# A change to a kernel

A Trainium2 kernel in Tile. Each change is traced through the code before it is run; then its result is given, and at the end why.

## The inputs

From the reference program:

~~~python
kernel_name = 'mk_adaln_d1_jaxref_r4_69b49a'
~~~

The reference program's inputs, by name, type and shape:

~~~text
L0_attn_out: float32 [4, 2048, 256]
L0_attn_Ww: float32 [256, 256]
L0_attn_Wr: float32 [256, 256]
L0_attn_decay: float32 [4]
L0_attn_log_alpha: float32 [4]
L0_ffn_w1_w: float32 [1024, 256]
L0_ffn_w1_s: float32 [1024]
L0_ffn_w2_w: float32 [1024, 256]
L0_ffn_w2_s: float32 [1024]
L0_ffn_h1_w: float32 [1024, 1024]
L0_ffn_h1_s: float32 [1024]
L0_ffn_h2_w: float32 [1024, 1024]
L0_ffn_h2_s: float32 [1024]
L0_ffn_w3_w: float32 [256, 1024]
L0_ffn_w3_s: float32 [256]
L0_c: float32 [4, 256]
L0_wmod: float32 [256, 1536]
~~~

## The kernel

This version passes the check below. Parts that the changes do not touch are left out, as marked.

~~~python
from contextlib import ExitStack, contextmanager
import numpy as np
import concourse.bass as bass
import concourse.tile as tile
from concourse import mybir
from concourse._compat import with_exitstack
F32 = mybir.dt.float32
FR = mybir.dt.float32r
BF = mybir.dt.bfloat16
U16 = mybir.dt.uint16
I32 = mybir.dt.int32
AF = mybir.ActivationFunctionType
ALU = mybir.AluOpType
AX = mybir.AxisListType
PSUM = bass.MemoryType.PSUM
DRAM = bass.MemoryType.DRAM
P = 128
C = 64
K = 32
IDENT = 0
KEPT = 128
DIFF, STRICT, PROW, TAIL = (KEPT + n for n in (0, 64, 128, 192))
NCONST = KEPT + 193
def constants():
    i = np.arange(P)
    t = (i % C)[:, None]
    col = np.arange(C)[None, :]
    out = np.zeros((P, NCONST), np.float32)
    out[:, IDENT:IDENT + P] = np.eye(P)
    out[:, DIFF:DIFF + C] = np.maximum(col - t, 0)
    out[:, STRICT:STRICT + C] = col > t
    out[:, PROW:PROW + C] = np.arange(C)
    out[:, TAIL] = C - 1 - i % C
    return out
def over(ap, dim, n):
    shape = list(ap.shape)
    shape.insert(dim, n)
    return ap.unsqueeze(dim).to_broadcast(shape)
class Engine:
    def __init__(self, eng):
        self.eng, self.last = eng, None
    def __getattr__(self, name):
        make = getattr(self.eng, name)
        def call(*args, **kwargs):
            made = make(*args, **kwargs)
            self.last = made.ins
            return made
        return call
@with_exitstack
def adaln_block_kernel(ctx: ExitStack, tc: tile.TileContext, x_in, ww, wr, decay, log_alpha, w1, w2, h1, h2, w3, scol,
                       s3, c_t, wmod, consts, out):
    nc = tc.nc
    B, T, D = x_in.shape
    H = decay.shape[0]
    HID = w1.shape[1]
    NK, NH = D // P, HID // P
    NS = T // C
    NP = NS // 2
    N = 2 * B * C
    EPS = 1e-5
    pe, dve, act, pool, sp = (Engine(e) for e in (nc.tensor, nc.vector, nc.scalar, nc.gpsimd, nc.sync))
    engines = (pe, dve, act, pool, sp)
    @contextmanager
    def stage():
        with ExitStack() as stack:
            for e in engines:
                if e.last is not None:
                    stack.enter_context(tc.issue_after(e.last))
            yield
    cp = ctx.enter_context(tc.tile_pool(name="const", bufs=1))
    ps2 = ctx.enter_context(tc.tile_pool(name="ps2", bufs=2, space=PSUM))
    ps1 = ctx.enter_context(tc.tile_pool(name="ps1", bufs=1, space=PSUM))
    pf = ctx.enter_context(tc.tile_pool(name="pf", bufs=3, space=PSUM))
    dp = ctx.enter_context(tc.tile_pool(name="dram", bufs=1, space=DRAM))
    kept = cp.tile([P, KEPT], F32, name="kept")
    ident = kept[:, IDENT:IDENT + P]
    wwT = cp.tile([P, NK, D], F32, name="wwT")
    wrT = cp.tile([P, 2, NK, D], F32, name="wrT")
    sc = cp.tile([P, 4, NH], F32, name="sc")
    LT = cp.tile([P, 4, C], F32, name="LT")
    NLT = cp.tile([P, 4, C], F32, name="NLT")
    gpT = cp.tile([P, 2, C], F32, name="gpT")
    gtail = cp.tile([P, H], F32, name="gtail")
    gC = cp.tile([P, 2], F32, name="gC")
    mod = cp.tile([P, 6, 2, D], F32, name="mod")
    half = cp.tile([P, 8], F32, name="half")
    SA, CA, GA, SB, CB, GB = range(6)
    fw1 = cp.tile([P, NK, HID], FR, name="fw1")
    fw2 = cp.tile([P, NK, HID], FR, name="fw2")
    fw3 = cp.tile([P, NH, D], FR, name="fw3")
    flag = cp.tile([1, 1], I32, name="flag")
    ys = [cp.tile([P, 2, D], F32, name=f"y{n}") for n in range(6)]
    rks = [cp.tile([P, 2, D], F32, name=f"rk{n}") for n in range(2)]
    keys = [cp.tile([P, 2, 2, 2, C + 1], F32, name=f"keys{n}") for n in range(2)]
    vs = [cp.tile([P, 2, D], F32, name=f"v{n}") for n in range(2)]
    rkgs = [cp.tile([P, 2, 2, 2, C], F32, name=f"rkg{n}") for n in range(2)]
    xn0 = rkgs[0].rearrange("q p n b t -> q (p n b t)").rearrange("q (n d) -> q n d", n=2)
    wkgs = [cp.tile([P, 2, D], F32, name=f"wkg{n}") for n in range(2)]
    hid = cp.tile([P, 2, D], F32, name="hid")
    IT = cp.tile([P, 2, 8, C], F32, name="IT")
    E = cp.tile([P, 2, 8, C], F32, name="E")
    S = cp.tile([P, 2, 4, C], F32, name="S")
    U = cp.tile([P, K, K], F32, name="U")
    Z = cp.tile([P, 16, K], F32, name="Z")
    Dm = cp.tile([P, 2, 8, K], F32, name="Dm")
    firsts = xn0, Dm.rearrange("q s u i -> q (s u i)").rearrange("q (n d) -> q n d", n=2)
    d1 = dp.tile([4, 2, 8, K, K], F32, name="d1")
    d2 = dp.tile([K, 4, 2, 8, K], F32, name="d2")
    fhs = [dp.tile([NH, P, NH, P], F32, name=f"fh{n}") for n in range(2)]
    dve.memset(half, -0.5)
    pool.memset(keys[0], 0.0)
    pool.memset(S, 0.0)
    pool.memset(wkgs[0], 0.0)
    ap = ctx.enter_context(tc.tile_pool(name="att", bufs=1))
    st = ctx.enter_context(tc.tile_pool(name="stats", bufs=2))
    def move(out, in_):
        sp.dma_start(out=out, in_=in_)
    def heads(t):
        return t.rearrange("q n (a d) -> q (n a) d", d=C)
    def load(s):
        for b in range(2):
            move(out=ys[s % 6][C * b:C * b + C], in_=x_in[b::2, s * C:(s + 1) * C, :].rearrange("q t d -> t q d"))
    def moments(s, tag="bs"):
        x = ys[s % 6]
        mv = st.tile([P, 2, 2], F32, tag="mv" + tag, name="mv", bufs=2)
        for n in range(2):
            bs = st.tile([P, 6], F32, tag="bs", name="bs")
            dve.bn_stats(bs, x[:, n, :])
            dve.bn_aggr(mv[:, n, :], bs)
        rs = st.tile([P, 2], F32, tag="rs" + tag, name="rs", bufs=2)
        dve.tensor_scalar(rs, mv[:, :, 1], EPS, None, ALU.add)
        pool.tensor_tensor(rs, rs, half[:, 0:2], ALU.pow)
        return mv, rs
    def modulated(to, s, got, shift, scale):
        x, (mv, rs) = ys[s % 6], got
        for n in range(2):
            dve.scalar_tensor_tensor(to[:, n, :], x[:, n, :], mv[:, n, 0:1], mod[:, scale, n, :], ALU.subtract, ALU.mult)
        for n in range(2):
            dve.scalar_tensor_tensor(to[:, n, :], to[:, n, :], rs[:, n:n + 1], mod[:, shift, n, :], ALU.mult, ALU.add)
    def local_hidden(s, hid, got):
        modulated(hid, s, got, SA, CA)
    def local_squares(hid):
        sq = ap.tile([P, 2, D], F32, tag="xn", name="sq")
        act.activation(sq, hid, AF.Square)
        return sq
    def local_sizes(sq):
        rn = st.tile([P, 8], F32, tag="rn", name="rn")
        dve.tensor_reduce(rn, heads(sq), AX.X, ALU.add)
        dve.tensor_scalar(rn, rn, 1e-24, None, ALU.max)
        pool.tensor_tensor(rn, rn, half, ALU.pow)
        return rn
    def local_units(s, hid, rn):
        pool.tensor_tensor(heads(rks[s % 2]), heads(hid), over(rn, 2, C), ALU.mult)
    def local_residual(s, hid):
        x = ys[s % 6]
        t = ap.tile([P, 2, D], F32, tag="tmp", name="gh")
        pool.tensor_tensor(t, hid, mod[:, GA], ALU.mult)
        pool.tensor_tensor(x, x, t, ALU.add)
    def local_keys(s, hid):
        key, rk = keys[s % 2], rks[s % 2]
        tp = ps2.tile([P, 2, 2, 2, P], F32, tag="a2", name="tp")
        for a, src in enumerate((hid, rk)):
            for p in range(2):
                for n in range(2):
                    pe.transpose(tp[:, a, p, n, :], src[:, n, p * P:(p + 1) * P], ident)
        k4, old = (t.rearrange("q p n b t -> q (p n b) t") for t in (key, keys[1 - s % 2]))
        if s > 0:
            act.copy(k4[:, :, 0:1], old[:, :, C:C + 1])
        act.copy(k4[:, :, 1:C + 1], tp[:, 1].rearrange("q p n (b t) -> q (p n b) t", t=C))
        hT = ap.tile([P, 2, 2, P], F32, tag="hT", name="hT")
        act.copy(hT[:, :, 0, :], tp[:, 0, :, 0, :])
        act.copy(hT[:, :, 1, :].rearrange("q p (b t) -> q p b t", t=C)[:, :, ::-1, :],
                 tp[:, 0, :, 1, :].rearrange("q p (b t) -> q p b t", t=C))
        return hT
    def local_reads(s):
        pool.tensor_tensor(rkgs[s % 2].rearrange("q p n b t -> q p (n b) t"),
                           keys[s % 2].rearrange("q p n b t -> q p (n b) t")[:, :, :, 1:C + 1], over(gpT, 2, 4), ALU.mult)
    def local_shift(s):
        rk, wkg = rks[s % 2], wkgs[s % 2]
        for b in range(2):
            if s > 0:
                move(out=wkg[C * b:C * b + 1], in_=rks[1 - s % 2][C * b + C - 1:C * b + C])
            move(out=wkg[C * b + 1:C * b + C], in_=rk[C * b:C * b + C - 1])
    def local_writes(s):
        w4 = wkgs[s % 2].rearrange("q n (a d) -> q n a d", d=C)
        pool.tensor_tensor(w4, w4, over(over(gtail, 1, 2), 3, C), ALU.mult)
    def local_values(s, hT):
        vp = ps1.tile([P, 2, D], F32, tag="a1", name="vp")
        for n in range(2):
            for k in range(NK):
                pe.matmul(vp[:, n, :], lhsT=hT[:, k, n, :], rhs=wwT[:, k, :], start=k == 0, stop=k == NK - 1)
        act.copy(vs[s % 2], vp)
    def local_grams(s, now=True):
        i, key = s % 2, keys[s % 2]
        G = ps2.tile([P, 2, 2, 256], F32, tag="a2", name="G")
# ... lines 196 to 203 left out
        def mask(m):
            to, at_, by = ((E, 0, NLT), (IT, 1, LT))[m]
            dve.tensor_tensor(to[:, i].rearrange("q (a n) t -> q a n t", n=2), g4[:, :, :, at_:at_ + C], over(by, 2, 2),
                              ALU.mult)
        if now:
            mask(0)
            mask(1)
        return mask
    def local_begin():
        for b in range(2):
            for k in range(2):
                r = slice(C * b + K * k, C * b + K * k + K)
                move(out=d1[2 * b + k].rearrange("s u j i -> j (s u) i"),
                     in_=E.rearrange("q s u i -> q (s u) i")[r, :, K * k:K * k + K])
        for g in range(2):
            move(out=U[C * g:C * g + C], in_=d1.rearrange("x s u j i -> (x s u) j i"))
        pool.memset(Z, 0.0)
        diag = Z.rearrange("q c i -> q (c i)")
        for g in range(2):
            pool.memset(diag[C * g:C * g + C, g::K + 2], 1.0)
    def local_inverse(j):
        n, w = j // 2 + 1, K - 1 - j
        t = ap.tile([P, 16, K], F32, tag="zt", name="zt")
        dve.tensor_tensor(t[:, 0:n, 0:w], Z[:, 0:n, j:j + 1].to_broadcast([P, n, w]), over(U[:, j, j + 1:K], 1, n),
                          ALU.mult)
        dve.tensor_tensor(Z[:, 0:n, j + 1:K], Z[:, 0:n, j + 1:K], t[:, 0:n, 0:w], ALU.add)
    def local_blocks():
        dst = d2.rearrange("(c g) x s u i -> g (x s u) c i", g=2)
        for g in range(2):
            move(out=dst[g], in_=Z[C * g:C * g + C])
        E4 = E.rearrange("q s (a n) i -> q (s a) n i", n=2)
        for b in range(2):
            for k in range(2):
                for n in range(2):
                    r = slice(C * (b ^ n) + K * k, C * (b ^ n) + K * k + K)
                    move(out=E4[r, :, n, K * k:K * k + K],
                         in_=d2[:, 2 * b + k].rearrange("j s (a n) i -> j (s a) n i", n=2)[:, :, n, :])
    def local_diagonal():
        E4, D4 = (t.rearrange("q s (a n) i -> q (s a) n i", n=2) for t in (E, Dm))
        dve.transpose(D4[:, :, 0, :], E4[:, :, 0, 0:K])
        for b in range(2):
            dve.transpose(D4[C * b:C * b + K, :, 1, :], E4[C * (1 - b):C * (1 - b) + K, :, 1, 0:K])
    def local_merge1():
        yp = ps2.tile([P, 2, 512], F32, tag="a2", name="yp")
        for i in range(2):
            for u in range(8):
                for b in range(2):
                    a, e, n, m = C * b, C * (b ^ u % 2), u % 2, (4 * i + u // 2) * K
                    pe.matmul(yp[e + K:e + C, n, m:m + K], lhsT=E[a:a + K, i, u, K:C], rhs=Dm[a:a + K, i, u, :],
                              start=True, stop=True)
        Y = ap.tile([P, 2, 8, K], F32, tag="zt", name="Y")
        for b in range(2):
            r = slice(C * b + K, C * b + C)
            act.copy(Y.rearrange("q s (a n) i -> q n (s a) i", n=2)[r],
                     yp[r, :, 0:8 * K].rearrange("q n (a i) -> q n a i", i=K))
        return Y
    def local_merge2(Y):
        ep = ps1.tile([P, 2, 8, K], F32, tag="a1", name="ep")
        for i in range(2):
            for u in range(8):
                for b in range(2):
                    a = C * b
                    pe.matmul(ep[a:a + K, i, u, :], lhsT=Y[a + K:a + C, i, u, :], rhs=E[a + K:a + C, i, u, K:C],
                              start=True, stop=True)
        for b in range(2):
            r = slice(C * b, C * b + K)
            act.copy(E[r, :, :, K:C], ep[r])
    UNITS = [(p, n, h, b) for p in range(2) for n in range(2) for h in range(2) for b in range(2)]
    BY_NH = [(p, n, h, b) for p in range(2) for b in range(2) for n in range(2) for h in range(2)]
    BY_NB = [(p, n, h, b) for p in range(2) for h in range(2) for n in range(2) for b in (1, 0)]
    def at(p, h):
        return slice(P * p + C * h, P * p + C * h + C)
    def rec_state(s):
        key, rkg, v = keys[s % 2], rkgs[s % 2], vs[s % 2]
        R = ps2.tile([P, 2, 512], F32, tag="a2", name="R")
        O = ps2.tile([P, 2, 512], F32, tag="a2", name="O")
        for p, n, h, b in UNITS:
            r, m = slice(C * h, C * h + C), (2 * n + p) * C
            e = C * (b ^ n)
            pe.matmul(R[e:e + C, h, m:m + C], lhsT=key[r, p, n, b, 0:C], rhs=S[r, b, 2 * p + n, :], start=True, stop=True)
        for p, n, h, b in BY_NH:
            r, o, m = slice(C * h, C * h + C), C * (h ^ n), (2 * p + b) * C
            pe.matmul(O[o:o + C, n, m:m + C], lhsT=S[r, b, 2 * p + n, :], rhs=rkg[r, p, n, b, :], start=True, stop=True)
        by = "q n (p h e) -> q h (n p) e"
        dve.tensor_tensor(v.rearrange(by, p=2, h=2), v.rearrange(by, p=2, h=2),
                          R[:, :, 0:256].rearrange("q h (m e) -> q h m e", e=C), ALU.subtract)
        oT = ap.tile([P, 4, 2, C], F32, tag="oT", name="oT", bufs=2)
        act.copy(oT.rearrange("q (p n) b t -> q n p (b t)", n=2), O[:, :, 0:256].rearrange("q n (p c) -> q n p c", p=2))
        return oT
    def rec_values(s):
        v = vs[s % 2]
        V = ps2.tile([P, 2, 512], F32, tag="a2", name="V")
        for p, n, h, b in BY_NB:
            q, e, u = slice(C * b, C * b + C), C * (b ^ n), 4 * h + 2 * p + n
            pe.matmul(V[q, n, at(p, h)], lhsT=E[e:e + C, s % 2, u, :], rhs=v[e:e + C, n, at(p, h)], start=True, stop=True)
        vn = ap.tile([P, 2, D], F32, tag="vn", name="vn")
        act.copy(vn, V[:, :, 0:D])
        return vn
    def rec_update(s, vn, oT):
        wkg = wkgs[s % 2]
        new = ps2.tile([P, 2, 2, 256], F32, tag="a2", name="new")
        OI, SS = new[:, :, 0, :], new[:, :, 1, :]
# ... lines 306 to 312 left out
        for p in range(2):
            m = slice(2 * p, 2 * p + 2)
            dve.scalar_tensor_tensor(S[:, :, m, :].rearrange("q b m e -> q b (m e)"),
                                     S[:, :, m, :].rearrange("q b m e -> q b (m e)"), gC[:, p:p + 1],
                                     SS[:, :, p * P:(p + 1) * P], ALU.mult, ALU.add)
        new4 = OI.rearrange("q b (m t) -> q m b t", t=C)
        if oT is None:
            oT = ap.tile([P, 4, 2, C], F32, tag="oT", name="oT", bufs=2)
# ... lines 321 to 324 left out
    def rec_out(s, oT):
        ap_ = ps1.tile([P, 2, D], F32, tag="a1", name="ap_")
        for n in range(2):
            for p in range(2):
                pe.matmul(ap_[:, n, :], lhsT=oT[:, 2 * p + n].rearrange("q b t -> q (b t)"), rhs=wrT[:, n, p, :],
                          start=p == 0, stop=p == 1)
        return ap_
    def rec_gain(s, ap_, eng=pool):
        y = ys[s % 6]
        t = ap.tile([P, 2, D], F32, tag="ga", name="ga")
        dve.tensor_tensor(t, ap_, mod[:, GA], ALU.mult)
        eng.tensor_tensor(y, y, t, ALU.add)
    def split(to, a, eng=None):
        act.copy(to[0], a)
        (eng or dve).tensor_tensor(to[1], a, to[0].bitcast(F32), ALU.subtract)
    def ffn_norm(s, got, xn=None):
        xn = ap.tile([P, 2, D], F32, tag="xn", name="xn") if xn is None else xn
        modulated(xn, s, got, SB, CB)
        return xn
    def ffn_turn(s, xn, hs, exact):
        tp = ps1.tile([P, NK, 2, P], F32, tag="a1", name="tpf")
        for k in range(NK):
            for n in range(2):
                pe.transpose(tp[:, k, n, :], xn[:, n, k * P:(k + 1) * P], ident)
        half_ = slice(s % 2 * B * C, (s % 2 + 1) * B * C)
        tp = tp.rearrange("q k n t -> q k (n t)")
        if exact:
            split([hs[:, :, 0, half_], hs[:, :, 1, half_]], tp)
        else:
            act.copy(hs[:, :, 0, half_], tp)
    class Ffn:
        GATED, GELU, LAST = 16, 64, 8
        UNITS = GATED + GELU + LAST
        def __init__(self, g, hs, fp, exact):
            self.g, self.a, self.fp, self.exact = g, hs, fp, exact
            self.parts = 2 if exact else 1
            self.next, self.new, self.coming, self.todo, self.lower, self.at = None, [], [], None, [], 0
        def run(self):
            for n, _ in enumerate(self.fractions()):
                while self.lower and self.lower[0][0] <= n:
                    self.lower.pop(0)[1]()
                self.at = n + 1
                yield
        def fractions(self):
            for o in range(NH):
                yield from self.gated(o)
            for layer in range(2):
                for o in range(NH):
                    yield from self.hidden(layer, o)
            yield from self.last()
        def cost(self, n):
            if n < self.GATED:
                got = (0.75, 0.7 if n == self.GATED - 1 else 0) if n % 2 else (0, 1.3)
            elif n < self.GATED + self.GELU:
                got = (0.75 if n % 4 == 1 else 0, 1.8 if n % 4 == 3 else 0)
            else:
                got = (0.75 if n == self.GATED + self.GELU + 1 or n >= self.UNITS - 3 and n % 2 else 0, 0)
            return 0.92, *got
        def boundary(self, n):
            left = -(n + 1 - self.GATED) % 32
            return 0.92 * left if n >= self.GATED - 4 and 0 < left < 4 else None
        def ring(self, k):
            return self.fp.tile([P, k, P], FR if self.exact else F32, tag="w", name="w", bufs=3)
        def fetch(self, src, o):
            t = self.ring(src.shape[0] // P)
            nc.sync.dma_start(out=t, in_=src[:, o:o + P].rearrange("(k p) o -> p k o", p=P))
            return t
        def acts(self, o):
            if o == 0:
                self.next = self.fp.tile([P, NH, self.parts, N], FR if self.exact else F32, tag="act", name="act")
            to = self.next[:, o, 0, :]
            if self.exact:
                to = self.fp.tile([P, N], F32, tag="raw", name="raw", bufs=4)
            return to
        def done(self, o, to, eng=dve, wait=0):
            if self.exact:
                high, low = (self.next[:, o, n, :] for n in range(2))
                act.copy(high, to)
                self.lower.append((self.at + wait, lambda: eng.tensor_tensor(low, to, high.bitcast(F32), ALU.subtract)))
            if o == NH - 1:
                self.a = self.next
        def product(self, ps, w, units):
            count = w.shape[1] * self.parts
            for m in range(count):
                k, i = divmod(m, self.parts)
                pe.matmul(ps, lhsT=w[:, k, :], rhs=self.a[:, k, i, :], start=m == 0, stop=m == count - 1)
                if (m + 1) * units % count == 0 and m < count - 1:
                    yield
        def gated(self, o):
            pair = []
            for w, src in ((fw1, w1), (fw2, w2)):
                ps = pf.tile([P, N], F32, tag="f", name="ps1")
                w = w[:, :, o * P:o * P + P] if self.exact else self.fetch(src, o * P)
                yield from self.product(ps, w, 1)
                pair.append(ps)
                if len(pair) == 1:
                    to = self.acts(o)
                    act.activation(to, ps, AF.Silu, scale=sc[:, 0, o:o + 1])
                    if self.todo:
                        self.done(*self.todo)
                    yield
            dve.scalar_tensor_tensor(to, pair[1], sc[:, 1, o:o + 1], to, ALU.mult, ALU.mult)
            self.todo = o, to, pool
            if o == NH - 1:
                self.done(o, to, wait=2)
# ... lines 430 to 432 left out
        def stream(self, m):
            if self.exact and m < 2 * NH:
                w = self.ring(NH)
                self.coming.append(w)
                act.dma_start(out=w.bitcast(F32), in_=fhs[m // NH][m % NH])
        def hidden(self, layer, o):
            ps = pf.tile([P, N], F32, tag="f", name="ps2")
            w = self.coming.pop(0) if self.exact else self.fetch((h1, h2)[layer], o * P)
            yield from self.product(ps, w, 4)
            to = self.acts(o)
            act.activation(to, ps, AF.Gelu, scale=sc[:, 2 + layer, o:o + 1])
            self.done(o, to, wait=2)
            self.stream(layer * NH + o + 3)
            yield
        def last(self):
            ps = [pf.tile([P, 2, D], F32, tag="f", name="ps3") for i in range(2)]
            most, count = (NH - 1) * self.parts, NH * self.parts
            def some(i, n, ms):
                at_ = slice((2 * i + n) * P, (2 * i + n + 1) * P)
                for d in (0,) if self.exact else range(0, D, P):
                    w = fw3 if self.exact else self.fetch(w3, d)
                    for m in ms if self.exact else range(count):
                        k, j = divmod(m, self.parts)
                        pe.matmul(ps[i][:, n, d:d + w.shape[2]], lhsT=self.a[:, k, j, at_], rhs=w[:, k, :],
                                  start=m == 0, stop=m == count - 1)
            for i in range(2):
                if self.exact:
                    some(i, 0, range(most))
                yield
                yield
            for i in range(2):
                some(i, 0, range(most, count))
                some(i, 1, range(count))
                t = ap.tile([P, 2, D], F32, tag="gb", name="gb")
                dve.tensor_tensor(t, ps[i], mod[:, GB], ALU.mult)
                self.new.append((2 * self.g + i, t))
                if self.g == NP - 1:
                    self.store(dve)
                yield
                yield
        def store(self, eng):
            s, t = self.new.pop(0)
            y = ys[s % 6]
            eng.tensor_tensor(y, y, t, ALU.add)
            for b in range(2):
                rows = out[b::2, s * C:(s + 1) * C, :].rearrange("q t d -> t q d")
                move(out=rows, in_=y[C * b:C * b + C])
    with tc.tile_pool(name="setup", bufs=1) as su:
        wmv = wmod.rearrange("(k p) o -> p k o", p=P)
        wm = [su.tile([P, NK, 2 * D], F32, name=f"wm{n}") for n in range(3)]
        act.dma_start(out=wm[0], in_=wmv[:, :, 0:2 * D])
        cT = su.tile([P, NK, B], F32, name="cT")
        move(out=cT, in_=c_t.rearrange("(k p) b -> p k b", p=P))
        dec = su.tile([P, 2, H], F32, name="dec")
        move(out=dec[:, 0, :], in_=decay.partition_broadcast(P))
        load(0)
        load(1)
        sk = su.tile([P, NCONST - KEPT], F32, name="sk")
        move(out=sk, in_=consts[:, KEPT:NCONST])
        move(out=kept, in_=consts[:, 0:KEPT])
        move(out=dec[:, 1, :], in_=log_alpha.partition_broadcast(P))
        load(2)
        move(out=wwT, in_=ww.rearrange("(k p) o -> p k o", p=P))
        parts = [(t, w, k) for t, w in ((fw1, w1), (fw2, w2)) for k in range(NK)]
        parts += [(fw3, w3, k) for k in range(0, NH, 4)] + [(fhs[n], w, k) for n, w in enumerate((h1, h2)) for k in range(NH)]
        staged, seen, known, gone = [], [], [], []
        def fetch(count):
            for n in range(count):
                t = su.tile([P, HID], F32, tag="st", name="st", bufs=14)
                _, w, k = parts[len(staged)]
                staged.append(t)
                k2 = HID // w.shape[1]
                act.dma_start(out=t.rearrange("q (k o) -> q k o", k=k2),
                              in_=w[P * k:P * (k + k2), :].rearrange("(k p) o -> p k o", p=P))
        bad = pf.tile([1, 512], F32, tag="f", name="bad")
        ones = su.tile([P, 1], BF, name="ones")
        dve.memset(ones, 1.0)
        def look(count):
            for n in range(len(seen), len(seen) + count):
                with stage():
                    low = su.tile([P, HID], BF, tag="low", name="low", bufs=3)
                    act.copy(low, staged[n].bitcast(U16).rearrange("q (o e) -> q o e", e=2)[:, :, 0])
                seen.append(low)
                if len(seen) - len(known) == 3:
                    counted()
        def counted():
            while len(known) < len(seen):
                n = len(known)
                known.append(n)
                with stage():
                    for m in range(2):
                        pe.matmul(bad, lhsT=ones, rhs=seen[n][:, 512 * m:512 * m + 512], start=n == 0 and m == 0,
                                  stop=n == len(parts) - 1 and m == 1)
        def keep(count):
            for n in range(count):
                at_ = 6 + len(gone)
                to, w, k = parts[at_]
                gone.append(at_)
                with stage():
                    act.dma_start(out=to[:, :, k, :].rearrange("o p c -> p o c"),
                                  in_=staged[at_].rearrange("q (o c) -> q o c", c=P))
        def part(at_, n):
            return sk[:, at_ - KEPT:at_ - KEPT + n]
        sg = su.tile([P, NK * B + H], F32, name="sg")
        gam = sg[:, NK * B:]
        act.activation(sg[:, 0:NK * B], cT.rearrange("q k b -> q (k b)"), AF.Sigmoid)
        act.activation(gam, dec[:, 0, :], AF.Sigmoid)
        scT = su.tile([P, NK, B], F32, name="scT")
        dve.tensor_tensor(scT.rearrange("q k b -> q (k b)"), cT.rearrange("q k b -> q (k b)"), sg[:, 0:NK * B], ALU.mult)
        scb = su.tile([P, NK, B, C], F32, name="scb")
        dve.tensor_copy(scb, over(scT, 3, C))
        with stage():
            fetch(12)
        lg = su.tile([P, H], F32, name="lg")
        with stage():
            act.activation(lg, gam, AF.Ln)
        def rows(n, k):
            return scb[:, k, 2 * n:2 * n + 2, :].rearrange("q b t -> q (b t)")
        def modulation(j):
            got = []
            for n in range(2):
                ps = pf.tile([P, 2, D], F32, tag="f", name="ps_mod")
                for k in range(NK):
                    pe.matmul(ps, lhsT=rows(n, k), rhs=wm[j][:, k, :], start=k == 0, stop=k == NK - 1)
                got.append(ps)
            return got
        with stage():
            got = [moments(0), moments(1)]
            for n, ps in enumerate(modulation(0)):
                dve.tensor_copy(mod[:, SA, n, :], ps[:, 0, :])
                dve.tensor_scalar(mod[:, CA, n, :], ps[:, 1, :], 1.0, None, ALU.add)
            lgc = su.tile([P, 2], F32, name="lgc")
            for h in range(2):
                r = slice(C * h, C * h + C)
                act.copy(lgc[r, :], lg[r, :].rearrange("q (p h) -> q h p", h=2)[:, h, :])
            for p in range(2):
                for h in range(2):
                    head = 2 * p + h
                    act.activation(LT[:, 2 * h + p, :], part(DIFF, C), AF.Exp, scale=lg[:, head:head + 1])
            act.activation(gtail, lg, AF.Exp, scale=part(TAIL, 1))
            for p in range(2):
                act.activation(gpT[:, p, :], part(PROW, C), AF.Exp, scale=lgc[:, p:p + 1])
            act.activation(gC, lgc, AF.Exp, scale=float(C))
        hids = [su.tile([P, 2, D], F32, name=f"hid{n}") for n in range(3)] + [hid]
        def begin(s, got):
            local_hidden(s, hids[s], got)
            sq = ap.tile([P, 2, D], F32, tag="xn", name="sq")
            dve.tensor_tensor(sq, hids[s], hids[s], ALU.mult)
            return local_sizes(sq)
        with stage():
            rn = begin(0, got[0])
            local_units(0, hids[0], rn)
        with stage():
            rn = begin(1, got[1])
            local_units(1, hids[1], rn)
            dve.tensor_tensor(LT, LT, over(part(STRICT, C), 1, 4), ALU.mult)
            dve.tensor_scalar(NLT, LT, -1.0, None, ALU.mult)
        look(2)
        with stage():
            hT0 = local_keys(0, hids[0])
        with stage():
            local_values(0, hT0)
        with stage():
            hT1 = local_keys(1, hids[1])
            masks = [local_grams(0, False), local_grams(1, False)]
        with stage():
            masks[0](0)
            masks[1](0)
        with stage():
            local_begin()
            local_shift(0)
            local_shift(1)
            masks[0](1)
            masks[1](1)
            got = moments(2)
        with stage():
            local_values(1, hT1)
        look(10)
        counted()
        with stage():
            rn = begin(2, got)
        with stage():
            for n in range(6):
                to, w, k = parts[n]
                k2 = HID // w.shape[1]
                dve.tensor_copy(to[:, k:k + k2, :].rearrange("q k o -> q (k o)"), staged[n])
            local_units(2, hids[2], rn)
        with stage():
            first = su.tile([K, K], F32, name="first")
            act.copy(first, U[P - K:P, 0, :])
            fetch(4)
            move(out=wm[1], in_=wmv[:, :, 2 * D:4 * D])
            move(out=wm[2], in_=wmv[:, :, 4 * D:6 * D])
            load(3)
            move(out=wrT[:, 0], in_=wr.rearrange("(k p) o -> p k o", p=P))
            for h in range(2):
                move(out=wrT[C * (1 - h):C * (1 - h) + C, 1], in_=wr.rearrange("(k h p) o -> h p k o", h=2, p=C)[h])
            s3b = su.tile([P, D], F32, name="s3b")
            move(out=s3b, in_=s3.partition_broadcast(P))
            move(out=sc, in_=scol)
        for j in range(K - 1):
            with stage():
                local_inverse(j)
        alc = su.tile([P, 2, 2], F32, name="alc")
        with stage():
            for h in range(2):
                r = slice(C * h, C * h + C)
                for n in range(2):
                    act.copy(alc[r, n, :], dec[r, 1, :].rearrange("q (p h) -> q h p", h=2)[:, h ^ n, :])
            act.activation(alc, alc, AF.Exp)
        with stage():
            for n, ps in enumerate(modulation(1)):
                act.copy(mod[:, GA, n, :], ps[:, 0, :])
                act.copy(mod[:, SB, n, :], ps[:, 1, :])
        keep(6)
        with stage():
            hT = local_keys(2, hids[2])
        with stage():
            for n, ps in enumerate(modulation(2)):
                act.activation(mod[:, CB, n, :], ps[:, 0, :], AF.Identity, bias=1.0)
                act.copy(mod[:, GB, n, :], ps[:, 1, :])
        look(4)
        counted()
        def bounded(to):
            ab = su.tile([P, D], F32, tag="size", name="size", bufs=2)
            dve.scalar_tensor_tensor(ab, to, -1.0, to, ALU.mult, ALU.max)
            dve.tensor_scalar(ab, ab, 0.25, None, ALU.max)
            dve.tensor_scalar(to, to, 0.0, 2.0, ALU.is_ge, ALU.mult)
            dve.scalar_tensor_tensor(to, to, -1.0, ab, ALU.add, ALU.mult)
        with stage():
            local_blocks()
            pool.tensor_copy(first[:, 0:1], Z[0:K, K // 2 - 1, K - 1:K])
        with stage():
            for n in range(2):
                bounded(mod[:, GA, n, :])
            local_writes(0)
            local_writes(1)
            local_reads(1)
        with stage():
            for n in range(2):
                bounded(mod[:, GB, n, :])
            dve.tensor_tensor(mod[:, GB], mod[:, GB], over(s3b, 1, 2), ALU.mult)
            local_residual(0, hids[0])
        with stage():
            got = moments(3)
            for p in range(2):
                for n in range(2):
                    dve.tensor_scalar(wrT[:, n, p, :], wrT[:, n, p, :], alc[:, n, p:p + 1], None, ALU.mult)
        with stage():
            local_diagonal()
            act.copy(first[:, 0:1], Dm[0:K, 1, 7, K - 1:K])
            fetch(6)
        keep(2)
        with stage():
            Y = local_merge1()
            local_residual(1, hids[1])
        with stage():
            local_merge2(Y)
        with stage():
            vn = rec_values(0)
            rn = begin(3, got)
        with stage():
            oT = rec_update(0, vn, None)
            local_shift(2)
            local_units(3, hid, rn)
            local_residual(2, hids[2])
        look(2)
        with stage():
            oT1 = rec_state(1)
        with stage():
            vn = rec_values(1)
        with stage():
            a = rec_out(0, oT)
        look(1)
        with stage():
            rec_gain(0, a, dve)
        with stage():
            oT = rec_update(1, vn, oT1)
        with stage():
            got = moments(0)
            a = rec_out(1, oT)
            local_shift(3)
        look(1)
        with stage():
            local_values(2, hT)
        with stage():
            hT = local_keys(3, hid)
        with stage():
            masks = [local_grams(2, False), local_grams(3, False)]
            ffn_norm(0, got, firsts[0])
        with stage():
            rec_gain(1, a, dve)
        look(2)
        counted()
        some = su.tile([1, 1], F32, name="some")
        with stage():
            got = moments(1)
        with stage():
            for m in range(2):
                masks[0](m)
        with stage():
            ffn_norm(1, got, firsts[1])
        with stage():
            dve.tensor_reduce(some, bad, AX.X, ALU.add)
            dve.tensor_scalar(flag, some, 0.0, None, ALU.is_gt)
        with stage():
            for m in range(2):
                masks[1](m)
            local_begin()
            local_values(3, hT)
            for k in range(NH):
                move(out=fhs[1][:, :, k, :], in_=h2[k * P:(k + 1) * P, :].rearrange("p (o c) -> o p c", c=P))
    val = nc.values_load(flag, min_val=0, max_val=1)
    COSTS = {"state": (1.05, 0.75, 0.6, (("a2", 2.6), ("a2", 2.6))), "merge1": (0.5, 0, 1.2, (("a2", 2.4),)),
             "merge2": (0.6, 0, 1.2, (("a1", 2.4),)), "V": (0.5, 0, 0.6, (("a2", 1.8),)),
             "update": (1.05, 1.7, 0, (("a2", 3.2),)), "out": (1.55, 0, 0, (("a1", 9.0),)), "gain": (0, 0.75, 0, ()),
             "fmom": (0, 1.3, 0, ()), "norm": (0, 2.0, 0, ()), "turn": (0.45, 0.75, 0.6, (("a1", 2.6),)),
             "mom": (0, 1.3, 0, ()), "hidden": (0, 2.0, 0, ()), "squares": (0, 0, 0.65, ()), "sizes": (0, 0.9, 0, ()),
             "keys": (0.85, 0, 1.7, (("a2", 2.9),)), "values": (1.55, 0, 0.6, (("a1", 2.5),)),
             "gram": (0.6, 1.4, 0, (("a2", 2.7),)), "row": (0, 0.55, 0, ()), "diag": (0, 1.3, 0, ())}
    class Beside:
        RANK = ("diag", "merge1", "merge2", "V", "update", "state1", "gram", "begin", "blocks", "keys", "gain", "out", "fmom",
                "norm", "turn", "units1", "row", "state0", "units0", "sizes", "squares", "shift", "reads", "values",
                "writes", "residual", "hidden", "mom", "load")
        SHARED = {"squares": "sizes", "norm": "turn"}
        APART = ("row", "mom", "hidden", "sizes")
        def __init__(self, exact, fp, done):
            self.exact, self.fp, self.hs, self.had = exact, fp, None, {}
            self.t, self.dve, self.act, self.limit, self.gated, self.taken, self.ahead = 0.0, 0.0, 0.0, None, False, False, False
            self.free = {"a1": [0.0], "a2": [0.0, 0.0]}
            self.done = dict.fromkeys(done, -20.0) | {("begin", 1): -2.0}
            self.todo = []
            for g in range(NP):
                self.pair(g)
            self.todo.sort(key=lambda e: self.RANK.index(f"{e[0][0]}{e[0][1] % 2}" if e[0][0] in ("state", "units") else e[0][0]))
        def add(self, kind, s, what, args, after, to=None):
            if (kind, s) not in self.done:
                self.todo.append(((kind, s), what, args, after, to))
        def step(self, s):
            oT = f"oT{s % 2}"
            self.add("state", s, rec_state, (s,), [("update", s - 1, 2.8), ("out", s - 2, 0), ("reads", s, 2.5)], oT)
            self.add("V", s, rec_values, (s,), [("merge2", s // 2, 4.2), ("state", s, 3.6), ("values", s, 3.5)], "vn")
            self.add("update", s, rec_update, (s, "vn", oT), [("V", s, 2.2), ("writes", s, 2.0)], oT)
            self.add("out", s, rec_out, (s, oT), [("update", s, 4.0), ("gain", s - 1, 0)], "ap")
            self.add("gain", s, rec_gain, (s, "ap"), [("out", s, 1.9), ("residual", s, 3.5)])
            self.add("fmom", s, lambda s: moments(s, "f"), (s,), [("gain", s, 3.0), ("norm", s - 2, 0)], f"fmv{s % 2}")
            self.add("norm", s, ffn_norm, (s, f"fmv{s % 2}"), [("fmom", s, 2.8), ("turn", s - 1, 0)], "xn")
            self.add("turn", s, self.turn, (s, "xn"), [("norm", s, 2.6)] + ([("gated", s // 2 - 1, 0)] if s > 1 else []))
        def local(self, s):
            g = s // 2
            self.add("load", s, load, (s,), [("store", s - 6, 0)] if s > 5 else [])
            self.add("mom", s, moments, (s,), [("load", s, 6.0), ("hidden", s - 1, 0)], "mv")
            self.add("hidden", s, local_hidden, (s, hid, "mv"),
                     [("mom", s, 2.8), ("keys", s - 1, 0), ("residual", s - 1, 1.5)])
            self.add("squares", s, local_squares, (hid,), [("hidden", s, 2.4), ("sizes", s - 1, 0)], "sq")
            self.add("sizes", s, local_sizes, ("sq",), [("squares", s, 1.2)], "rn")
            self.add("units", s, local_units, (s, hid, "rn"), [("sizes", s, 1.5), ("shift", s - 1, 0), ("keys", s - 2, 0)])
            self.add("residual", s, local_residual, (s, hid), [("units", s, 0)])
            self.add("keys", s, local_keys, (s, hid), [("units", s, 4.0), ("values", s - 1, 0), ("gram", s - 2, 0),
                                                       ("state", s - 2, 0), ("reads", s - 2, 0)], "hT")
            self.add("reads", s, local_reads, (s,), [("keys", s, 2.0), ("state", s - 2, 0)])
            self.add("values", s, local_values, (s, "hT"), [("keys", s, 2.4), ("V", s - 2, 0)])
            self.add("shift", s, local_shift, (s,), [("units", s, 3.0), ("update", s - 2, 0)])
            self.add("writes", s, local_writes, (s,), [("shift", s, 4.5)])
            self.add("gram", s, local_grams, (s,), [("keys", s, 2.8), ("V", g * 2 - 1, 0), ("update", g * 2 - 1, 0)])
        def pair(self, g):
            a, b = 2 * g, 2 * g + 1
            if g > 0:
                self.add("diag", g, local_diagonal, (), [("blocks", g, 10.0)])
                self.add("merge1", g, local_merge1, (), [("diag", g, 2.2)], "Y")
                self.add("merge2", g, local_merge2, ("Y",), [("merge1", g, 3.2)])
            self.step(a)
            self.step(b)
# ... lines 806 to 812 left out
        def turn(self, s, xn):
            if s % 2 == 0:
                self.hs = self.fp.tile([P, NK, 2 if self.exact else 1, N], FR if self.exact else F32, tag="hs",
                                       name="hs", bufs=1)
            ffn_turn(s, xn, self.hs, self.exact)
        def ready(self, key, after):
# ... lines 819 to 835 left out
        def hinders(self, n, soon):
            key = self.todo[n][0]
            kept = self.t, self.dve, self.act, {k: list(v) for k, v in self.free.items()}
            self.takes(key)
            self.t = kept[0]
            late = any(m < n and kept[0] < r < kept[0] + 4 and self.todo[m][0][0] not in self.APART
                       and (self.ready(self.todo[m][0], self.todo[m][3]) or 0) > r + 0.1 for r, m in soon)
            self.t, self.dve, self.act, self.free = kept
            return late
        def takes(self, key):
            on_pe, on_dve, on_act, tiles = COSTS.get(key[0], (0, 0, 0, ()))
            start = self.t
            self.passed(on_pe, on_dve, on_act)
            for k, time in tiles:
                self.free[k].sort()
                self.free[k][0] = max(start + time, self.dve + 0.3 if on_dve else 0, self.act + 0.3 if on_act else 0)
            if key[0] == "gain":
                self.free["a1"] = [self.dve + 0.3]
        def issue(self, e):
            key, what, args, _, to = e
            self.todo.remove(e)
            with stage():
                got = what(*(self.had[a] if isinstance(a, str) else a for a in args))
            if to:
                self.had[to] = got
            if key[0] in self.SHARED:
                self.taken = True
# ... lines 863 to 866 left out
        def run(self, until=None):
            while True:
                soon = [(r, n) for n, e in enumerate(self.todo) if (r := self.ready(e[0], e[3])) is not None]
                now = next((n for r, n in soon if r <= self.t and not self.hinders(n, soon)), None)
                if now is not None:
                    self.issue(self.todo[now])
                elif until and until not in self.done:
                    self.t = max(self.t + 0.2, min(soon)[0])
                else:
                    return
        def passed(self, on_pe, on_dve, on_act):
            self.t += on_pe
            if on_dve:
                self.dve = max(self.dve, self.t) + on_dve
            if on_act:
                self.act = max(self.act, self.t) + on_act
    SET_UP = [(kind, s) for s in range(4) for kind in (
# ... lines 884 to 888 left out
    def steps(exact):
        for e in engines:
            e.last = None
        with tc.tile_pool(name="ffn", bufs=2) as fp:
            beside = Beside(exact, fp, SET_UP)
            for s in range(2):
                with stage():
                    beside.turn(s, firsts[s])
            f = None
            for g in range(NP):
# ... lines 899 to 902 left out
                while True:
# ... lines 904 to 910 left out
                    if before and n == Ffn.GATED + 1:
                        with stage():
                            before.store(pool)
                        beside.done["store", 2 * g - 1] = beside.t
                    if g < NP - 1 and n == Ffn.UNITS - 3:
                        with stage():
                            f.store(pool)
                        beside.done["store", 2 * g] = beside.t
                    if n == Ffn.GATED - 1:
# ... lines 920 to 927 left out
def kernel(**inputs):
# ... lines 929 to 941 left out
    for name, a in given.items():
        a = np.ascontiguousarray(a)
        arrays[f"in_{name}_dram"] = a
        args.append(nc.dram_tensor(f"in_{name}_dram", a.shape, mybir.dt.from_np(a.dtype), kind="ExternalInput").ap())
    shape = g["L0_attn_out"].shape
    args.append(nc.dram_tensor("out_0_dram", shape, F32, kind="ExternalOutput").ap())
# ... lines 948 to 952 left out
~~~

## The check

Each version is built for the chip and then run in the instruction-level simulator with its race detector on. The run must end, and the outputs must be finite and agree with the reference within bounds. A version can fail by a data race, a semaphore race, a deadlock, NaN or inf, wrong values, a read of memory that it has not written, or a refusal by the build. The simulator fills memory that was never written with NaN and refuses most reads of bytes that still belong to an earlier tile. Tile gives a tile its slot at its first write; tiles of one tag take their slots in the order in which the code first writes them, while other ready work may be reordered; a deadlock over slots is found when the kernel is built. The race detector takes semaphore waits and drains, with what follows from them, as order. Queue order serves between TensorE's matmuls and transposes, except in the row-tile case below; on another engine it does not order a compute instruction's write after an earlier compute instruction's read, whatever the distance. It also counts as data races, when nothing orders them, two engines on one PSUM bank and 32-partition quadrant, reads included; two matmuls from different row tiles of one tiling mode into one bank and quadrant; and two Pool instructions in which different Q7 cores both read or both write the same 16 partitions, the cores being counted from each operand's start partition. A wait on an engine's compute instruction covers its earlier compute instructions. Most reads of SBUF or PSUM bytes last written under another tensor's name are refused, padding included.

## Change 1, to the kernel above

~~~diff
--- before.py
+++ after.py
@@ -498,7 +498,7 @@
         staged, seen, known, gone = [], [], [], []
         def fetch(count):
             for n in range(count):
-                t = su.tile([P, HID], F32, tag="st", name="st", bufs=14)
+                t = su.tile([P, HID], F32, tag="st", name="st", bufs=12)
                 _, w, k = parts[len(staged)]
                 staged.append(t)
                 k2 = HID // w.shape[1]
@@ -506,15 +506,12 @@
                               in_=w[P * k:P * (k + k2), :].rearrange("(k p) o -> p k o", p=P))
         bad = pf.tile([1, 512], F32, tag="f", name="bad")
         ones = su.tile([P, 1], BF, name="ones")
-        dve.memset(ones, 1.0)
         def look(count):
             for n in range(len(seen), len(seen) + count):
                 with stage():
-                    low = su.tile([P, HID], BF, tag="low", name="low", bufs=3)
+                    low = su.tile([P, HID], BF, tag="low", name="low", bufs=8)
                     act.copy(low, staged[n].bitcast(U16).rearrange("q (o e) -> q o e", e=2)[:, :, 0])
                 seen.append(low)
-                if len(seen) - len(known) == 3:
-                    counted()
         def counted():
             while len(known) < len(seen):
                 n = len(known)
@@ -542,7 +539,7 @@
         scb = su.tile([P, NK, B, C], F32, name="scb")
         dve.tensor_copy(scb, over(scT, 3, C))
         with stage():
-            fetch(12)
+            fetch(8)
         lg = su.tile([P, H], F32, name="lg")
         with stage():
             act.activation(lg, gam, AF.Ln)
@@ -587,7 +584,6 @@
             local_units(1, hids[1], rn)
             dve.tensor_tensor(LT, LT, over(part(STRICT, C), 1, 4), ALU.mult)
             dve.tensor_scalar(NLT, LT, -1.0, None, ALU.mult)
-        look(2)
         with stage():
             hT0 = local_keys(0, hids[0])
         with stage():
@@ -607,8 +603,7 @@
             got = moments(2)
         with stage():
             local_values(1, hT1)
-        look(10)
-        counted()
+        look(6)
         with stage():
             rn = begin(2, got)
         with stage():
@@ -644,15 +639,14 @@
             for n, ps in enumerate(modulation(1)):
                 act.copy(mod[:, GA, n, :], ps[:, 0, :])
                 act.copy(mod[:, SB, n, :], ps[:, 1, :])
-        keep(6)
+        keep(4)
         with stage():
             hT = local_keys(2, hids[2])
         with stage():
             for n, ps in enumerate(modulation(2)):
                 act.activation(mod[:, CB, n, :], ps[:, 0, :], AF.Identity, bias=1.0)
                 act.copy(mod[:, GB, n, :], ps[:, 1, :])
-        look(4)
-        counted()
+        look(2)
         def bounded(to):
             ab = su.tile([P, D], F32, tag="size", name="size", bufs=2)
             dve.scalar_tensor_tensor(ab, to, -1.0, to, ALU.mult, ALU.max)
@@ -662,6 +656,8 @@
         with stage():
             local_blocks()
             pool.tensor_copy(first[:, 0:1], Z[0:K, K // 2 - 1, K - 1:K])
+            pool.memset(ones, 1.0)
+        counted()
         with stage():
             for n in range(2):
                 bounded(mod[:, GA, n, :])
@@ -669,9 +665,14 @@
             local_writes(1)
             local_reads(1)
         with stage():
-            for n in range(2):
-                bounded(mod[:, GB, n, :])
-            dve.tensor_tensor(mod[:, GB], mod[:, GB], over(s3b, 1, 2), ALU.mult)
+            local_diagonal()
+            act.copy(first[:, 0:1], Dm[0:K, 1, 7, K - 1:K])
+            fetch(4)
+        keep(2)
+        with stage():
+            fetch(2)
+        with stage():
+            Y = local_merge1()
             local_residual(0, hids[0])
         with stage():
             got = moments(3)
@@ -679,15 +680,8 @@
                 for n in range(2):
                     dve.tensor_scalar(wrT[:, n, p, :], wrT[:, n, p, :], alc[:, n, p:p + 1], None, ALU.mult)
         with stage():
-            local_diagonal()
-            act.copy(first[:, 0:1], Dm[0:K, 1, 7, K - 1:K])
-            fetch(6)
-        keep(2)
-        with stage():
-            Y = local_merge1()
+            local_merge2(Y)
             local_residual(1, hids[1])
-        with stage():
-            local_merge2(Y)
         with stage():
             vn = rec_values(0)
             rn = begin(3, got)
@@ -696,14 +690,19 @@
             local_shift(2)
             local_units(3, hid, rn)
             local_residual(2, hids[2])
+        with stage():
+            fetch(4)
+        with stage():
+            oT1 = rec_state(1)
+        with stage():
+            vn = rec_values(1)
         look(2)
         with stage():
-            oT1 = rec_state(1)
-        with stage():
-            vn = rec_values(1)
+            for n in range(2):
+                bounded(mod[:, GB, n, :])
+            dve.tensor_tensor(mod[:, GB], mod[:, GB], over(s3b, 1, 2), ALU.mult)
         with stage():
             a = rec_out(0, oT)
-        look(1)
         with stage():
             rec_gain(0, a, dve)
         with stage():
@@ -712,7 +711,7 @@
             got = moments(0)
             a = rec_out(1, oT)
             local_shift(3)
-        look(1)
+        look(2)
         with stage():
             local_values(2, hT)
         with stage():
@@ -722,16 +721,20 @@
             ffn_norm(0, got, firsts[0])
         with stage():
             rec_gain(1, a, dve)
+        look(4)
+        counted()
+        some = su.tile([1, 1], F32, name="some")
+        with stage():
+            got = moments(1)
         look(2)
         counted()
-        some = su.tile([1, 1], F32, name="some")
-        with stage():
-            got = moments(1)
+        with stage():
+            ffn_norm(1, got, firsts[1])
+        look(22 - len(seen))
+        counted()
         with stage():
             for m in range(2):
                 masks[0](m)
-        with stage():
-            ffn_norm(1, got, firsts[1])
         with stage():
             dve.tensor_reduce(some, bad, AX.X, ALU.add)
             dve.tensor_scalar(flag, some, 0.0, None, ALU.is_gt)
~~~

### Trace

1. Hunks in order.
- `st` ring: `bufs` 14 -> 12, [P, 1024] F32, 4 KiB per slot.
- `ones` memset leaves DVE. The `low` ring goes 3 -> 8 (2 KiB slots). The automatic `counted()` at three pending is gone.
- The first `fetch(12)` becomes `fetch(8)`.
- `look(2)` goes. `look(10); counted()` becomes `look(6)`.
- `keep(6)` becomes `keep(4)`. `look(4); counted()` becomes `look(2)`.
- `pool.memset(ones, 1.0)` and then `counted()` come after `local_blocks`.
- The GB bounding moves later. `local_diagonal`, `fetch(4)`, `keep(2)`, `fetch(2)` and `local_merge1` move up. `local_residual(0)` now shares the merge1 stage and `local_residual(1)` the merge2 stage.
- New `fetch(4)` before `rec_state(1)`. `look(2)` moves behind `rec_values(1)`, and the GB bounding follows it.
- Later looks: 2, 4 with `counted`, 2 with `counted`, then `22 - len(seen)` with `counted`. `ffn_norm(1)` precedes `masks[0]`.

2. Number of parts. `modulated` and the [P, 2, D] tiles go with D = 256, so NK = 2. `fw3` contributes `range(0, NH, 4)`, and GATED = 16 = 2·NH gives NH = 8, HID = 1024. Parts: fw1 0-1, fw2 2-3, fw3 4-5, fhs[0] 6-13, fhs[1] 14-21, which makes 22. Old fetches 12+4+6 = 22; new 8+4+4+2+4 = 22. Looks: 6+2+2+2+4+2 = 18, and the last is 22-18 = 4. The stop flag `n == len(parts) - 1` is reached at n = 21. These totals agree.

3. `ones`: who writes it before the first read? The first matmul on it is in the first `counted()`, traced after the stage with `pool.memset(ones, 1.0)`. GpSimd may write SBUF, and Tile supplies the semaphore to PE. Nothing calls `counted` earlier, since the automatic call is removed. Closed.

4. `low` ring of 8. `look(6)` fills 0-5 and `look(2)` fills 6-7. `counted()` reads all eight. The next looks 2+2+4 take 8-15, each slot already having its matmuls traced before it. `counted`, then 16-17, `counted`, then 18-21. No look needs a slot whose reader comes later in the code. The growth is 8·2 - 3·2 = 10 KiB, less 8 KiB from `st`, so 2 KiB net; a space sum is not called for.

5. `bad` in `pf` tag `f`, three slots. It is first written now at the first `counted()`, after modulation(0), (1) and (2), whose copies out are traced earlier. It holds one slot until `tensor_reduce(some, bad, ...)`. No other `f` tile is written between those points. Closed.

6. `st` ring of 12, by hand. Question: does every new fetch find a slot whose readers precede it?
- `fetch(8)`: staged 0-7, eight slots.
- `look(6)` reads 0-5; the `dve.tensor_copy` loop reads 0-5.
- `fetch(4)` in the `first` stage: staged 8-11, all twelve slots held at first write or reused from 0-5.
- `keep(4)` reads 6-9. `look(2)` reads 6 and 7, so seen = 8.
- `fetch(4)` after `local_diagonal`: staged 12-15. Tiles 0-5 are finished, so slots exist.
- `keep(2)`: `at_ = 6 + len(gone)` = 10, 11.
- `fetch(2)`: staged 16, 17. Tiles 0-5 account for six reuses, now all used. Live are 8-17, ten tiles; 6 and 7 are done.
- `fetch(4)` before `rec_state(1)`: staged 18 and 19 take the slots of 6 and 7. Staged 20 needs another. Live then are 8-19, exactly twelve.

7. Which of 8-19 can be released before staged 20 is written? Tiles 8 and 9 have the keep DMA read done, but also the read `act.copy(low, staged[n].bitcast(U16)...)` for n = 8 and 9. That copy is traced by the `look(2)` which the diff places after `vn = rec_values(1)`. Tiles 10-19 are read by still later looks. So every holder waits for a look written after the fetch.

8. Could the scheduler move the copy of staged[8] ahead of the DMA for staged[20]? `look` opens `with stage():`, and `stage` enters `tc.issue_after(e.last)` for each engine. The fetch is `act.dma_start(out=t...)`, on the same Activation wrapper. Its last DMA (staged 21) becomes `act.last`; `rec_state(1)`'s `act.copy(oT...)` is ordered behind it, `rec_values(1)`'s `act.copy(vn...)` behind that, and the look copy behind that. Inside the fetch stage the four DMAs are not chained to each other, but the one for staged 21 must itself have a slot, and tag order puts 20 before it. So the copy waits for DMA 21, DMA 21 waits for a released slot, and the release waits for the copy. That is a cycle on every schedule.

9. Cross-check on the old constants. With 14 slots, `fetch(6)` (staged 16-21) needs tiles 0-7 released; looks by then were 2+10+4 = 16, and keep had covered 6-11. It fits. The new version has seen only 8 by the last fetch and needs 10. The disagreement is real.

10. Keep totals. Old: 6+2 gives parts 6-13, all eight k of fhs[0]. New: 4+2 gives 6-11. `to[:, :, k, :]` for k = 6 and 7 of `fhs[0]` is written by nobody; the closing loop writes only `fhs[1]`. `stream` reads `fhs[m // NH][m % NH]` whole in the exact branch. If that branch runs, it reads unwritten DRAM. Which branch the inputs select is not shown, and this is met only after a build.

11. The moved stages. `local_merge1` reads `Dm` and `E` after `local_diagonal`. `Y` in tag `zt` is read by `local_merge2` before another `zt` tile. `local_residual` uses tag `tmp` on Pool. GB bounding touches `mod[:, GB]` and `s3b` only, whose first further reader is the Ffn. `firsts[1]` is `Dm`, whose merge1 reads are earlier, and Tile orders the overwrite. `masks[0]` after `ffn_norm(1)` shares only `IT`/`E` with `G`. Nothing here fails.

12. Weighing. The slot cycle on `st` (staged 20 against the look of staged 8) is certain and found when the kernel is built. The missing two keeps would be a read of unwritten DRAM, but later and dependent on the branch. The forecast is a deadlock over slots at build.

Verdict before the run: it deadlocks (chance of passing: 2 in 100).

### Result

The version deadlocked.

~~~text
DeadlockException: Deadlock detected!
Tile st_758 (needed by I-759, InstDMACopy from kernel.py::45) is waiting for a slot of tag 'st' (without tag= or offset=, a tile's tag is its name) of pool 'setup' (bufs=12); all of that tag's slots are held by st_371, st_373, st_375, st_377, st_575, st_577, st_579, st_581, st_585, st_587, st_754, st_756.
If the tiles on a line above must be live at the same time, raise bufs= for their tag or give some of them another tag.
  line 951, in kernel: with tile.TileContext(nc, schedule_with_timeline_sim=True) as tc:
~~~

## Trying a fix

Steps 6 to 8 hold: `st_758` is staged 20, and the twelve holders are staged 8 to 19. A repair must put `look(2)` for 8 and 9 before `fetch(4)`. Step 10's missing parts 12 and 13 need another `keep(2)`, placed there too.

~~~diff
--- before.py
+++ after.py
@@ -691,4 +691,6 @@
             local_units(3, hid, rn)
             local_residual(2, hids[2])
+        look(2)
+        keep(2)
         with stage():
             fetch(4)
@@ -697,5 +699,4 @@
         with stage():
             vn = rec_values(1)
-        look(2)
         with stage():
             for n in range(2):
~~~

Staged 18 and 19 take the slots of 6 and 7; 20 and 21 take those of 8 and 9, now kept and looked at first. Looks still total 22, and at most eight `low` tiles await `counted()`. Keeps total 8, so `fhs[0]` is whole. The rings together grow 2 KiB; by the printed tiles `setup` still fits, near 204 of 208 KiB. A race in the moved stages remains possible but unlikely. Chance of passing: 83 in 100.

The patched version passed the check.

The run confirms that the slots of `st` no longer close a cycle. It does not test `keep(2)` alone or show which branch ran, and the patched version was not run on a chip. The patch cures the fault for the check. It gives up placing the look at staged 8 and 9 behind `rec_values(1)`. The "must" of the try is too strict: the look at 8 and 9 has only to come before the fetch of staged 20, so splitting `fetch(4)` in two around that look would also break the cycle. The 204 of 208 KiB stays an estimate.

## Why change 1 failed

A slot frees only after all its tile's readers, so a reader that forced issue order puts behind a fetch cannot release a slot for it. That is how Tile releases a tile, and `stage()` with `tc.issue_after(e.last)` supplies the order. Before the change, 16 looks and six keeps ahead of `fetch(6)` had finished tiles 0 to 11 and also 14 and 15, which no keep reads; 14 slots need only 22 - 14 = 8 finished tiles there. The second fault's rule, from the code: each part of `fhs[0]` needs its own keep before the whole is read.

On a chip. The build stops while the instructions are being ordered, so no program exists and nothing reaches a chip.

The trace in hindsight. The slot count in steps 6 to 8 decided it.

False, step 11: GB bounding touches "`mod[:, GB]` and `s3b` only"; `bounded` also writes the scratch `ab`, tag `size`. Same step: `masks[0]` "shares only `IT`/`E` with `G`"; it also reads `NLT` and `LT`. Neither changes the outcome.

Step 10's second fault stands in the code: keeps 4+2 = 6 leave k = 6 and 7 of `fhs[0]` unwritten. No run shows it alone, since the first version stopped at build and the patched version adds `keep(2)`, making 8. Step 10 leaves the branch chosen open, and the results do not settle it.

To carry over. When a staging ring shrinks and fetches, reads and looks are reordered under forced issue order, count before each fetch how many tiles have had all their readers written, and compare with the tiles that will be staged once that fetch is done, minus `bufs` (here 8 against 22 - 12 = 10). Also total every per-tile copy, such as the keeps, against the number of parts that it has to cover (here the eight parts 6 to 13).
